# Gated cross-attention with position bias, then a gated product-key expert layer

A Trainium2 kernel in raw Bass, and a series of changes to it. Each change is traced through the code, then its result is given.

The kernel handles 64 tiles of 128 tokens on hand-placed SBUF buffers and the eight PSUM banks, and every order between engines is an explicit semaphore wait. A first loop normalises each tile of X, computes masked attention scores, exponentials and the gated residual, with PE, ScalarE and VectorE working on neighbouring tiles. The tiles are then normalised again and transposed into ZT, and 16 groups of four tiles are scored against the product keys. In that part VectorE finds the top eight entries, Pool builds candidate codes and weights, ScalarE copies PSUM results out, and PE turns codes and weights into token order. A last loop builds one-hot tables from the codes, runs the expert matmuls and stores the result two tiles at a time.

## The inputs

The reference program's inputs, by name, type and shape:

~~~text
x: float32 [128, 64, 128]
ctx_1024: float32 [128, 64, 128]
itok_BxS_8_8191: int32 [128, 64]
itok_BxS2_1_8191: int32 [128, 64]
mask_BxSxS2_if1: int32 [128, 64, 64]
g_xattn: float32 [1]
g_ffn: float32 [1]
L0_xattn_W_q: float32 [128, 128]
L0_xattn_W_k: float32 [128, 128]
L0_xattn_W_v: float32 [128, 128]
L0_xattn_W_o: float32 [128, 128]
L0_ffn_gamma: float32 [128]
L0_ffn_beta: float32 [128]
L0_ffn_w_q: float32 [2048, 128]
L0_ffn_keys: float32 [8, 32, 2, 128]
L0_ffn_key_in: float32 [1024, 128]
L0_ffn_key_out: float32 [1024, 128]
~~~

## The kernel

This version passes the check below. Parts that the changes do not touch are left out, as marked.

~~~python
import concourse.bass as bass
from concourse import mybir
from contextlib import ExitStack
import numpy as np
F32 = mybir.dt.float32
BF16 = mybir.dt.bfloat16
F16 = mybir.dt.float16
I32 = mybir.dt.int32
U16 = mybir.dt.uint16
ALU = mybir.AluOpType
ACT = mybir.ActivationFunctionType
AX = mybir.AxisListType
P = 128
B, S, D = 128, 64, 128
T = B * S // P
H, HD = 16, 8
HG = H // 4
HP = H // 2
XPIECE = 8
FH, NK, K8 = 8, 32, 8
LO = NK * NK // P
QROWS, KROWS = 9, 6
ROWS = QROWS + KROWS
G4 = 4
PAIRS = [(a, b) for a in range(K8) for b in range(K8) if (a + 1) * (b + 1) <= K8]
NC = len(PAIRS)
BLOCKS = [(0, slice(0, 1), slice(0, 8)), (8, slice(1, 2), slice(0, 4)), (12, slice(2, 4), slice(0, 2)),
          (16, slice(4, 8), slice(0, 1))]
HALF = P // 2
Q32 = P // 4
MASKED = -1.0e30
EPS = 1e-5
W_SCALE = 2.0 ** 14
W2_SCALE = 2.0 ** 11
QK_SCALE = 2.0 ** 4
SCORE = QK_SCALE ** 2
SLOPES = [float(np.float32((2.0 ** (-8.0 / H)) ** i)) for i in range(1, H + 1)]
def bf16_parts(v):
    out, rest = [], np.asarray(v, np.float32)
    for _ in range(3):
        top = (rest.view(np.uint32) & np.uint32(0xFFFF0000)).view(np.float32)
        out.append(top)
        rest = rest - top
    return out
def shape_constants():
    s = bf16_parts(-np.asarray(SLOPES, np.float32) * np.float32(SCORE))
    slope_rows = np.stack([np.repeat(s[j], S) for _ in range(3) for j in range(3)])
    of_batch = np.zeros((KROWS, P), np.float32)
    of_batch[0:3, 0:S] = 1.0
    of_batch[3:6, S:P] = 1.0
    copy = (np.arange(P) // HD) % 4
    low = -np.stack([copy >= 2, copy % 2 == 1], 1).astype(np.float32)
    return np.ascontiguousarray(slope_rows, np.float32), of_batch, np.ascontiguousarray(low)
def wait(eng, sem, value):
    if not (isinstance(value, int) and value <= 0):
        eng.wait_ge(sem, value)
def steps(eng, body, n, lead=2, tail=2):
    for i in range(lead):
        body(i, i // 2, i % 2)
    with eng.Fori(lead // 2, (n - tail) // 2) as j:
        for par in range(2):
            body(2 * j + par, j, par)
    for i in range(n - tail, n):
        body(i, i // 2, i % 2)
class Chain:
    def __init__(self, eng, sem, start=0):
        self.eng, self.sem, self.base, self.n = eng, sem, start, 0
    def at(self, base):
        self.base, self.n = base, 0
    def add(self, ins):
        self.n += 1
        ins.then_inc(self.sem, 1)
    def settle(self, but=0):
        wait(self.eng, self.sem, self.base + self.n - but)
    def link(self, ins):
        self.add(ins)
        self.settle()
def rows(ap, count):
    s = list(ap.shape)
    return ap.unsqueeze(len(s)).broadcast_to(s + [count])
def gated_block(nc, x, ctx, qpos, kpos, mask, g_x, g_f, wq, wk, wv, wo, gamma, beta, w_ffn, keys,
# ... lines 82 to 86 left out
    krows_d = nc.dram_tensor("krows_d", (B, 3, H * S), BF16, kind="Internal").ap()
    qrows_d = nc.dram_tensor("qrows_d", (B, 3, 3, S), BF16, kind="Internal").ap()
# ... lines 89 to 91 left out
    with es:
        def sb(name, shape, dt=F32):
            return es.enter_context(nc.sbuf_tensor(name, shape, dt))[:]
        def sem(name):
            return es.enter_context(nc.semaphore(name))
        X = sb("X", [P, T, D])
        ZT = sb("ZT", [P, T * P])
# ... lines 99 to 111 left out
        A = sb("A", [P, 2, P, HALF], F16)
        WORDS = 24576
        AR = sb("AR", [P, WORDS])
        def carver(area, total, start=0):
            at = [start]
            def carve(shape, dt=F32):
                n = int(np.prod(shape[1:]))
                words = n if dt in (F32, I32) else (n + 1) // 2
                v = area[0:shape[0], at[0]:at[0] + words]
                at[0] += (words + 7) // 8 * 8
                assert at[0] <= total, at[0]
                if dt != F32:
                    v = v.bitcast(dt)
                if len(shape) > 2:
                    names = "abcd"[:len(shape) - 1]
                    v = v.rearrange(f"p ({' '.join(names)}) -> p {' '.join(names)}",
                                    **{c: shape[1 + q] for q, c in enumerate(names)})
                return v
# ... lines 130 to 146 left out
        E = carve([P, H, S])
        ET = carve([P, HP, P])
# ... lines 149 to 191 left out
        wFull = carve([P, 2, P])
        carve, at = carver(AR, WORDS, shared)
        Bm = [carve([P, 2, 2, LO, P], F16) for _ in range(2)]
        oh = carve([P, 2, LO, P], F16)
        GG = [carve([P, LO, 2, P]) for _ in range(2)]
        p2 = [carve([P, LO, 2, Q32]) for _ in range(2)]
        Pt = [carve([P, LO, 2, Q32]) for _ in range(2)]
        yb = [carve([P, 2, D]) for _ in range(2)]
        PS = es.enter_context(nc.psum_tensor("PS", [P, 8, 512], F32))[:]
        in_w, in_p, in_m = (sem("in_" + n) for n in "wpm")
        in_x = [sem(f"in_x{n}") for n in range(T // XPIECE)]
        ids, zeros, const_rows, prep = sem("ids"), sem("zeros"), sem("const_rows"), sem("prep")
        w_T, w_T_sb, w2_ps, w2_sb, gates_ok = (sem(n) for n in ("w_T", "w_T_sb", "w2_ps", "w2_sb", "gates_ok"))
        parts_ok, parts_out, std_in, std_out = (sem(n) for n in ("parts_ok", "parts_out", "std_in", "std_out"))
        ctx_in = [sem(f"ctx_in{n}") for n in range(2)]
        rows_in = [sem(f"rows_in{n}") for n in range(2)]
        xn_ready, in_T, in_T_sb = sem("xn_ready"), sem("in_T"), sem("in_T_sb")
# ... lines 209 to 211 left out
        e_T, e_T_sb, av_ok, attn_ok = (sem(n) for n in ("e_T", "e_T_sb", "av_ok", "attn_ok"))
        attn_T, attn_T_sb, wo_ok, x2_ok, stat_ok = (
            sem(n) for n in ("attn_T", "attn_T_sb", "wo_ok", "x2_ok", "stat_ok"))
        dve0, dve1, dve2 = (sem(f"dve{n}") for n in range(3))
        z_ok, z_T, z_sb, z_stat, bn_ok = (sem(n) for n in ("z_ok", "z_T", "z_sb", "z_stat", "bn_ok"))
        xs_ok, sim_ps, sim_sb = (sem(n) for n in ("xs_ok", "sim_ps", "sim_sb"))
        idx_ok, val_ok, ccode_ok, planes_ok, diff_ok, exp_ok, rsum_ok = (
            sem(n) for n in ("idx_ok", "val_ok", "ccode_ok", "planes_ok", "diff_ok", "exp_ok", "rsum_ok"))
        picks_ok, picks_T, picks_sb, split_ok, hl_ok, w_ok, rest_ok, oh_zero = (
            sem(n) for n in ("picks_ok", "picks_T", "picks_sb", "split_ok", "hl_ok", "w_ok", "rest_ok", "oh_zero"))
        iota_ok = sem("iota_ok")
        picks_hot = sem("picks_hot")
        z_act, shift_ok = sem("z_act"), sem("shift_ok")
        a_ok, p_ps, p2_sb, pt_ok, g_ok = (sem(n) for n in ("a_ok", "p_ps", "p2_sb", "pt_ok", "g_ok"))
        o_ps, gel_sb, f_ps, y_ok = (sem(n) for n in ("o_ps", "gel_sb", "f_ps", "y_ok"))
        row_tile, poolc = sem("row_tile"), sem("poolc")
        oh_ok, lo_hot = sem("oh_ok"), sem("lo_hot")
        y_out = [sem(f"y_out{n}") for n in range(2)]
        def placed(gi, part):
            two = PS[:, 2 * (gi % 2):2 * (gi % 2) + 2, :].rearrange("p b n -> p (b n)")
            return two.rearrange("p (t a c l) -> p l a c t", a=2, c=2, l=LO)[:, :, :, part, :]
        block = es.enter_context(nc.Block())
        @block.sync
        def _(sp):
            sp.dma_start(posI[:, 0, :], qpos).then_inc(in_p, 16)
            sp.dma_start(posI[:, 1, :], kpos).then_inc(in_p, 16)
            sp.dma_start(srow_f, slope_rows).then_inc(in_p, 16)
            sp.dma_start(brow_f, of_batch).then_inc(in_p, 16)
            sp.dma_start(low, low_rows).then_inc(in_p, 16)
            for n, w in enumerate((wq, wk, wv, wo)):
                sp.dma_start(wnat[:, n, :], w).then_inc(in_w, 16)
            sp.dma_start(gates[:, 0:1], g_x.unsqueeze(0).broadcast_to([P, 1])).then_inc(in_w, 16)
            sp.dma_start(gates[:, 1:2], g_f.unsqueeze(0).broadcast_to([P, 1])).then_inc(in_w, 16)
            sp.dma_start(bn[:, 0:1], gamma.unsqueeze(1)).then_inc(in_w, 16)
            sp.dma_start(bn[:, 1:2], beta.unsqueeze(1)).then_inc(in_w, 16)
            sp.dma_start(wfn, w_ffn.rearrange("(m p) d -> p m d", p=P)).then_inc(in_w, 16)
            for a in range(2):
                sp.dma_start(keyn[:, a, :, :], keys[4 * a:4 * a + 4].rearrange("h k a d -> (h k) a d")).then_inc(in_w, 16)
            sp.dma_start(kinn, key_in.rearrange("(p l) d -> p l d", l=LO)).then_inc(in_w, 16)
            sp.dma_start(kout, key_out.rearrange("(p l) d -> p l d", l=LO)).then_inc(in_w, 16)
            for n in range(0, T, XPIECE):
                sp.dma_start(X[:, n:n + XPIECE, :], x_t[:, n:n + XPIECE, :]).then_inc(in_x[n // XPIECE], 16)
            sp.dma_start(maskI, mask_t).then_inc(in_m, 16)
            sp.wait_ge(parts_ok, 1)
            sp.dma_start(krows_d, kparts).then_inc(parts_out, 16)
            for b in range(3):
                sp.dma_start(qrows_d[:, :, b, :], qparts).then_inc(parts_out, 16)
            for par in range(2):
                sp.dma_start(lrow[par][QROWS:ROWS, :], brow_b).then_inc(const_rows, 16)
            sp.wait_ge(parts_out, 64)
            def load(i, j, par):
                wait(sp, in_T, i - 1)
                sp.dma_start(cb[par], ctx_t[i, :, :]).then_inc(ctx_in[par], 16)
                wait(sp, row_tile, 4 * i - 4)
                sp.dma_start(rrow[par][QROWS:ROWS, :], krows_t[i, :, :]).then_inc(rows_in[par], 16)
                sp.dma_start(lrow[par][0:QROWS, :].rearrange("r (c q) -> r c q", c=2), qrows_t[i, :, :, :]).then_inc(rows_in[par], 16)
            steps(sp, load, T)
            def store(p, j, par):
                wait(sp, y_ok, p + 1)
                sp.dma_start(out_t[:, bass.ds(2 * p, 2), :], yb[par]).then_inc(y_out[par], 16)
            steps(sp, store, T // 2)
            for par in range(2):
                sp.wait_ge(y_out[par], 16 * T // 4)
        @block.gpsimd
        def _(pool):
# ... lines 277 to 290 left out
            pool.iota(iota, pattern=[[1, P], [0, HALF]], base=0, channel_multiplier=0,
                      allow_small_or_imprecise_dtypes=True).then_inc(iota_ok, 1)
            pool.iota(iotaL, pattern=[[1, LO], [0, P]], base=0, channel_multiplier=0,
                      allow_small_or_imprecise_dtypes=True).then_inc(iota_ok, 1)
            pool.memset(planes, 0.0).then_inc(iota_ok, 1)
            pool.wait_ge(iota_ok, 3)
            def weight_rest(g):
                wait(pool, picks_sb, g + 1)
                pool.nop(nofuse=True)
                pool.tensor_tensor(wRest, wFull, w1[:, bass.ds(2 * g, 2), :], ALU.subtract).then_inc(rest_ok, 1)
            def candidates(g, first=False):
                if not first:
                    weight_rest(g - 1)
                wait(pool, idx_ok, G4 * g + G4)
                pool.nop(nofuse=True)
                pool.tensor_scalar(i8f[:, 0], i8[:, 0], float(NK), 1.0, ALU.mult, ALU.mult).then_inc(poolc, 1)
                pool.tensor_copy(i8f[:, 1], i8[:, 1]).then_inc(poolc, 1)
                wait(pool, poolc, 2 * g + 2)
                wait(pool, planes_ok, g)
                for at, ra, rb in BLOCKS:
                    na, nb = ra.stop - ra.start, rb.stop - rb.start
                    last = pool.tensor_tensor(ccode[:, :, at:at + na * nb].rearrange("p t (a b) -> p t a b", a=na),
                                              rows(i8f[:, 0, :, ra], nb),
                                              i8f[:, 1, :, rb].unsqueeze(2).broadcast_to([P, G4 * FH, na, nb]), ALU.add)
                last.then_inc(ccode_ok, 1)
                wait(pool, val_ok, g + 1)
                wait(pool, picks_ok, g)
                pool.tensor_tensor(wgt, val, rows(val[:, :, 0], K8), ALU.subtract).then_inc(diff_ok, 1)
                wait(pool, picks_hot, g + 1)
                wait(pool, ccode_ok, g + 1)
                pool.nop(nofuse=True)
                for c, (a, b) in enumerate(PAIRS):
                    k0 = (a + 1) * (b + 1) - 1
                    last = pool.tensor_tensor(planes[:, c, :, k0:K8], planes[:, c, :, k0:K8],
                                              rows(ccode[:, :, c], K8 - k0), ALU.mult)
                last.then_inc(planes_ok, 1)
                wait(pool, rsum_ok, g + 1)
                wait(pool, picks_T, g)
                pool.tensor_tensor(wnorm, wgt, rows(wsum, K8), ALU.mult).then_inc(picks_ok, 1)
            candidates(0, first=True)
            candidates(1)
            with pool.Fori(2, T // G4) as g:
                candidates(g)
            weight_rest(T // G4 - 1)
            pool.wait_ge(picks_T, T // G4)
            pool.wait_ge(split_ok, T // G4)
            pool.wait_ge(hl_ok, T // G4)
            pool.wait_ge(w_ok, T // G4)
            pool.memset(oh, 0.0).then_inc(oh_zero, 1)
            def lo_hots(p, buf, q):
                wait(pool, oh_ok, p + 1)
                wait(pool, p_ps, 4 * p + 2 * q - 6)
                pool.nop(nofuse=True)
                toks = slice(HALF * q, HALF * q + HALF)
                for part, w in enumerate((w1, w2)):
                    last = pool.tensor_tensor(Bm[buf][:, :, part, :, toks], oh[:, :, :, toks],
                                              w[:, bass.ds(p, 1), toks].unsqueeze(1).broadcast_to([P, 2, LO, HALF]), ALU.mult)
                last.then_inc(lo_hot, 1)
            def weigh(p, par, gi):
                wait(pool, pt_ok, 4 * p + gi + 1)
                wait(pool, gel_sb, 4 * p + 4)
                g = GG[par][:, :, :, Q32 * gi:Q32 * gi + Q32]
                pool.tensor_tensor(g, g, Pt[gi % 2], ALU.mult).then_inc(g_ok, 1)
            lo_hots(0, 0, 0)
            lo_hots(0, 0, 1)
# ... lines 356 to 367 left out
        def _(act):
            act.wait_ge(in_w, 16 * 13)
            act.activation(gates[:, 2:4], gates[:, 0:2], ACT.Tanh).then_inc(gates_ok, 1)
            act.wait_ge(std_in, 1)
            act.activation(lnt[:, 2, :], lnt[:, 1, :], ACT.Sqrt).then_inc(std_out, 1)
            def inputs_out(i):
                wait(act, in_T, i + 1)
                wait(act, v_ps, i)
                act.activation(xT, PS[:, 0, 0:P], ACT.Copy)
                src = PS[:, 0, P:2 * P].rearrange("p (b k) -> p b k", b=2)
                act.activation(cT, src.unsqueeze(2).broadcast_to([P, 2, 2, S]), ACT.Copy).then_inc(in_T_sb, 1)
            def q_high(i):
                wait(act, q_ps, i + 1)
                wait(act, row_tile, 4 * i)
                act.activation(Qp.rearrange("p a b -> p (a b)"), PS[:, 1, :], ACT.Copy).then_inc(q_hi, 1)
            def k_high(i):
                wait(act, k_ps, i + 1)
                wait(act, row_tile, 4 * i)
                act.activation(Kp.rearrange("p a b -> p (a b)"), PS[:, 2, :], ACT.Copy).then_inc(k_hi, 1)
            def v_out(i, par):
                wait(act, v_ps, i + 1)
                wait(act, av_ok, i - 1)
                for h2 in range(2):
                    r = slice(64 * h2, 64 * h2 + 64)
                    src = PS[r, 0, 256:512].rearrange("p (b h a d) -> p b h a d", b=2, h=HP, a=2)
                    last = act.activation(Vb[par][r, :, :, h2, 0:HD], src[:, :, :, h2, :], ACT.Copy)
                last.then_inc(v_sb, 1)
# ... lines 395 to 402 left out
            def step(i, j, par):
# ... lines 404 to 406 left out
                for n in range(2):
                    wait(act, shifted, 2 * i + n + 1)
                    act.activation(Ef[:, 512 * n:512 * n + 512], Ef[:, 512 * n:512 * n + 512], ACT.Exp,
                                   scale=1.0 / SCORE).then_inc(probs, 1)
                    if n == 0 and not last:
                        k_high(i + 1)
# ... lines 413 to 417 left out
                for n in range(2):
                    wait(act, e_T, 2 * i + n + 1)
                    act.activation(ETf[:, 512 * n:512 * n + 512], PS[:, 5 + n, :], ACT.Copy).then_inc(e_T_sb, 1)
                if not (isinstance(i, int) and i >= T - 2):
                    inputs_out(i + 2)
            def attn_out(i):
                wait(act, attn_T, i + 1)
                wait(act, wo_ok, i)
                act.activation(aT, PS[:, 1, 0:P], ACT.Copy).then_inc(attn_T_sb, 1)
            steps(act, step, T, lead=4)
            attn_out(T - 2)
            attn_out(T - 1)
            act.wait_ge(std_in, 2)
            act.activation(lnt[:, 2, :], lnt[:, 1, :], ACT.Sqrt).then_inc(std_out, 1)
            def normalise2(c, par):
                wait(act, z_T, c - 1)
                for k in range(2, 4):
                    i = 4 * c + k
                    last = act.activation(zb[par][:, k:k + 1, :], X[:, bass.ds(i, 1), :], ACT.Identity,
                                          bias=lnt[:, 0, bass.ds(i, 1)], scale=rstd[:, bass.ds(i, 1)])
                last.then_inc(z_act, 1)
            act.wait_ge(shift_ok, 1)
            normalise2(0, 0)
            def z_out(c, j, par):
                if not (isinstance(c, int) and c == T // 4 - 1):
                    normalise2(c + 1, 1 - par)
                wait(act, z_T, c + 1)
                act.activation(ZT[:, bass.ds(c * 512, 512)], PS[:, par, :], ACT.Copy).then_inc(z_sb, 1)
            steps(act, z_out, T // 4)
            act.wait_ge(std_in, 3)
            act.activation(bn[:, 7:8], bn[:, 4:5], ACT.Sqrt).then_inc(std_out, 1)
            act.wait_ge(bn_ok, 1)
            act.wait_ge(z_sb, T // 4)
            def picks_out(g):
                wait(act, picks_T, g + 1)
                wait(act, split_ok, g)
                wait(act, rest_ok, g)
                act.activation(codeT.rearrange("p a b -> p (a b)"), PS[:, 2, 0:256], ACT.Copy)
                weights = PS[:, 2, 256:512].rearrange("p (a b) -> p a b", a=2)
                act.activation(w1[:, bass.ds(2 * g, 2), :], weights, ACT.Copy, scale=W_SCALE)
                act.activation(wFull, weights, ACT.Copy, scale=W_SCALE).then_inc(picks_sb, 1)
            def lists_out(g):
                wait(act, split_ok, g + 1)
                act.activation(hi16[:, bass.ds(2 * g, 2), :], codeHL[:, 0], ACT.Copy)
                act.activation(lo16[:, bass.ds(2 * g, 2), :], codeHL[:, 1], ACT.Copy).then_inc(hl_ok, 1)
                wait(act, rest_ok, g + 1)
                act.activation(w2[:, bass.ds(2 * g, 2), :], wRest, ACT.Copy, scale=W2_SCALE).then_inc(w_ok, 1)
            def normed(i, par):
                wait(act, sim_ps, i - 1)
                act.activation(xs[par], ZT[:, bass.ds(i * P, P)], ACT.Identity, bias=bn[:, 6:7],
                               scale=bn[:, 5:6]).then_inc(xs_ok, 1)
            normed(0, 0)
            def exponentials(g):
                wait(act, diff_ok, g + 1)
                act.activation(wgt, wgt, ACT.Exp).then_inc(exp_ok, 1)
            def select(g, first=False, second=False, last=False):
                for k in range(G4):
                    i = G4 * g + k
                    if not (last and k == G4 - 1):
                        normed(i + 1, (k + 1) % 2)
                    wait(act, sim_ps, i + 1)
                    wait(act, idx_ok, i - 1)
                    act.activation(sim[k % 2].rearrange("p a h k -> p (a h k)"), PS[:, k % 2, :], ACT.Copy).then_inc(sim_sb, 1)
                    if not first:
                        if k == 1:
                            exponentials(g - 1)
                            if not second:
                                lists_out(g - 2)
                        if k == 3:
                            picks_out(g - 1)
            select(0, first=True)
            select(1, second=True)
            with act.Fori(2, T // G4 - 1) as g:
                select(g)
            select(T // G4 - 1, last=True)
            exponentials(T // G4 - 1)
            lists_out(T // G4 - 2)
            picks_out(T // G4 - 1)
            lists_out(T // G4 - 1)
            def second_part(p, gi):
                n = 4 * p + gi
                wait(act, p_ps, n + 1)
                wait(act, pt_ok, n - 1)
                act.activation(p2[gi % 2], placed(gi, 1),
                               ACT.Copy, scale=1.0 / W2_SCALE).then_inc(p2_sb, 1)
            def gelu(p, par, k):
                m = 4 * p + k
                wait(act, o_ps, m + 1)
                wait(act, f_ps, p - 1)
                act.activation(GG[par][:, 2 * k:2 * k + 2].rearrange("p l h t -> p (l h t)"), PS[:, 4 + k % 2, :],
                               ACT.Gelu).then_inc(gel_sb, 1)
# ... lines 509 to 512 left out
            def step2(p, j, par):
                second_part(p, 2)
                second_part(p, 3)
                if not (isinstance(p, int) and p == T // 2 - 1):
                    for k in range(4):
                        gelu(p + 1, 1 - par, k)
                    second_part(p + 1, 0)
                    second_part(p + 1, 1)
            steps(act, step2, T // 2)
        @block.tensor
        def _(pe):
            pe.wait_ge(ids, 6)
            pe.wait_ge(in_w, 16 * 13)
            for n in range(4):
                last = pe.transpose(PS[:, 0, n * P:n * P + P], wnat[:, n, :], idf)
# ... lines 528 to 543 left out
            def inputs_T(i, j, par):
                wait(pe, xn_ready, i + 1)
                wait(pe, ctx_in[par], 16 * (j + 1))
                wait(pe, v_sb, i)
                pe.transpose(PS[:, 0, 0:P], xnb[par], idf)
                pe.transpose(PS[:, 0, P:2 * P], cb[par], idf).then_inc(in_T, 1)
# ... lines 550 to 589 left out
            def probs_T(i):
                for n in range(2):
                    wait(pe, probs, 2 * i + n + 1)
                    wait(pe, e_T_sb, 2 * i + n - 1)
                    for c in range(4):
                        p = 4 * n + c
                        last = pe.transpose(PS[:, 5 + n, c * P:c * P + P],
                                            E[:, 2 * p:2 * p + 2, :].rearrange("p h k -> p (h k)"), idf)
                    last.then_inc(e_T, 1)
# ... lines 599 to 607 left out
            def attn_turn(i):
                wait(pe, attn_ok, i + 1)
                wait(pe, attn_T_sb, i)
                wait(pe, q_sb, min(i + 4, T) if isinstance(i, int) else i + 4)
                pe.transpose(PS[:, 1, 0:P], attn.rearrange("p h d -> p (h d)"), idf).then_inc(attn_T, 1)
            def attn_wo(i):
                wait(pe, attn_T_sb, i + 1)
                wait(pe, x2_ok, i)
                wait(pe, k_sb, min(i + 4, T) if isinstance(i, int) else i + 4)
                pe.matmul(PS[:, 2, 0:P], aT, WoT, start=True, stop=True).then_inc(wo_ok, 1)
            inputs_T(0, 0, 0)
            project(0)
# ... lines 620 to 636 left out
            attn_wo(T - 2)
            attn_turn(T - 1)
            attn_wo(T - 1)
            pe.wait_ge(x2_ok, T)
            def z_turn(c, j, par):
                wait(pe, z_ok, c + 1)
                wait(pe, z_act, c + 1)
                wait(pe, z_sb, c - 1)
                for k in range(4):
                    last = pe.transpose(PS[:, par, k * P:k * P + P], zb[par][:, k, :], idf)
                last.then_inc(z_T, 1)
            steps(pe, z_turn, T // 4)
            pe.wait_ge(z_sb, T // 4)
            pe.wait_ge(z_stat, T // 4)
            def picks_turn(g):
                wait(pe, picks_sb, g)
                wait(pe, planes_ok, g + 1)
                for q in range(2):
                    cols = slice(16 * q, 16 * q + 16)
                    for c in range(NC):
                        pe.matmul(PS[:, 2, q * P:q * P + P], planes[:, c, cols, :].rearrange("p a b -> p (a b)"), idh,
                                  start=(c == 0), stop=(c == NC - 1))
                wait(pe, picks_ok, g + 1)
                for q in range(2):
                    cols = slice(16 * q, 16 * q + 16)
                    last = pe.transpose(PS[:, 2, 256 + q * P:256 + q * P + P],
                                        wnorm[:, cols, :].rearrange("p a b -> p (a b)"), idf)
                last.then_inc(picks_T, 1)
            def sims(g, first=False):
                for k in range(G4):
                    i = G4 * g + k
                    wait(pe, xs_ok, i + 1)
                    wait(pe, sim_sb, i - 1)
                    pe.matmul(PS[:, k % 2, :], xs[k % 2], W2, start=True, stop=True).then_inc(sim_ps, 1)
                    if k == 3 and not first:
                        picks_turn(g - 1)
            sims(0, first=True)
            sims(1)
            with pe.Fori(2, T // G4) as g:
                sims(g)
            picks_turn(T // G4 - 1)
            pe.wait_ge(picks_sb, T // G4)
            def expert_in(p, par, k):
                m = 4 * p + k
                wait(pe, gel_sb, m - 1)
                for n in range(2):
                    last = pe.matmul(PS[:, 4 + k % 2, n * 256:n * 256 + 256], kinT[:, 2 * k + n, :],
                                     ZT[:, bass.ds(p * 256, 256)], start=True, stop=True)
                last.then_inc(o_ps, 1)
# ... lines 686 to 696 left out
            def expert_out(p, par):
                wait(pe, g_ok, 4 * p + 4)
                wait(pe, y_ok, p)
                for half in range(2):
                    for l in range(LO):
                        last = pe.matmul(PS[:, 6, half * P:half * P + P], GG[par][:, l, half, :], kout[:, l, :],
                                         start=(l == 0), stop=(l == LO - 1))
                last.then_inc(f_ps, 1)
# ... lines 705 to 721 left out
        def _(dve):
            ch = Chain(dve, dve0)
            def layernorm_scale(which, done):
                me, m2e, mo, m2o = (stats[:, :, n] for n in (1, 2, 4, 5))
                ch.add(dve.tensor_tensor(mean, me, mo, ALU.add))
                ch.add(dve.tensor_tensor(lnt[:, 0, :], me, mo, ALU.subtract))
                ch.add(dve.tensor_tensor(lnt[:, 1, :], m2e, m2o, ALU.add))
                ch.settle()
                ch.add(dve.tensor_scalar(mean, mean, 0.5, None, ALU.mult))
                ch.add(dve.tensor_tensor(lnt[:, 0, :], lnt[:, 0, :], lnt[:, 0, :], ALU.mult))
                ch.add(dve.tensor_scalar(lnt[:, 1, :], lnt[:, 1, :], 1.0 / D, EPS, ALU.mult, ALU.add))
                ch.settle()
                dve.scalar_tensor_tensor(lnt[:, 1, :], lnt[:, 0, :], 0.25, lnt[:, 1, :], ALU.mult, ALU.add).then_inc(std_in, 1)
                dve.wait_ge(std_out, done)
                ch.link(dve.reciprocal(rstd, lnt[:, 2, :]))
            dve.wait_ge(in_p, 80)
            ch.link(dve.tensor_copy(posF, posI))
            for h in range(H):
# ... lines 740 to 756 left out
            for n, (w, scale) in enumerate(((WqT, QK_SCALE / float(np.sqrt(HD))), (WkT, QK_SCALE))):
                for copy in range(4):
                    dve.tensor_scalar(w[:, :, :, copy, :], PS[:, 0, n * P:n * P + P].rearrange("p (r g d) -> p g r d", g=HG, r=4),
                                      scale, None, ALU.mult)
            dve.tensor_copy(WvT, PS[:, 0, 2 * P:3 * P])
            dve.tensor_copy(WoT, PS[:, 0, 3 * P:4 * P]).then_inc(w_T_sb, 1)
            dve.wait_ge(w_T, 2)
            dve.tensor_copy(keyT.rearrange("p a b k -> p (a b k)"), PS[:, 1, :]).then_inc(w_T_sb, 1)
            dve.wait_ge(w_T, 3)
            dve.tensor_copy(kinT.rearrange("p a b -> p (a b)"), PS[:, 2:4, :].rearrange("p a b -> p (a b)")).then_inc(w_T_sb, 1)
            dve.wait_ge(gates_ok, 1)
            ch.add(dve.tensor_scalar(gates[:, 3:4], gates[:, 3:4], 1.0 / W_SCALE, None, ALU.mult))
            for i in range(T):
                if i % XPIECE == 0:
                    dve.wait_ge(in_x[i // XPIECE], 16)
                dve.bn_stats(stats[:, i:i + 1, :], X[:, i:i + 1, :]).then_inc(stat_ok, 1)
            dve.wait_ge(w2_ps, 1)
            dve.tensor_copy(W2, PS[:, 4, :]).then_inc(w2_sb, 1)
            dve.wait_ge(stat_ok, T)
            layernorm_scale(0, 1)
            dve.wait_ge(in_m, 16)
            def normalise(i, par):
                wait(dve, in_T, i - 1)
                dve.tensor_scalar(xnb[par].unsqueeze(1), X[:, bass.ds(i, 1), :], mean[:, bass.ds(i, 1)], rstd[:, bass.ds(i, 1)],
                                  ALU.subtract, ALU.mult).then_inc(xn_ready, 1)
            def mask_term(i, par):
                wait(dve, row_tile, 4 * i - 4)
                dve.tensor_scalar(mb[par].unsqueeze(1), maskI[:, bass.ds(i, 1), :], 0.0, MASKED, ALU.is_equal,
                                  ALU.mult).then_inc(mask_ok, 1)
            def q_low(i):
                wait(dve, q_hi, i + 1)
                dve.scalar_tensor_tensor(Qp.rearrange("p a b -> p (a b)"), Qp.rearrange("p a b -> p (a b)"), low[:, 0:1],
                                         PS[:, 1, :], ALU.mult, ALU.add).then_inc(q_sb, 1)
            def k_low(i):
                wait(dve, k_hi, i + 1)
                dve.scalar_tensor_tensor(Kp.rearrange("p a b -> p (a b)"), Kp.rearrange("p a b -> p (a b)"), low[:, 1:2],
                                         PS[:, 2, :], ALU.mult, ALU.add).then_inc(k_sb, 1)
            def residual(i):
                wait(dve, wo_ok, i + 1)
                xi = X[:, bass.ds(i, 1), :]
                dve.scalar_tensor_tensor(xi, PS[:, 2, 0:P].unsqueeze(1), gates[:, 2:3], xi, ALU.mult,
                                         ALU.add).then_inc(x2_ok, 1)
                wait(dve, x2_ok, i + 1)
                dve.bn_stats(stats[:, bass.ds(i, 1), :], xi).then_inc(stat_ok, 1)
            normalise(0, 0)
            normalise(1, 1)
# ... lines 803 to 805 left out
            LINKS = 3
            link1 = Chain(dve, dve1)
            def step(i, j, par):
# ... lines 809 to 816 left out
                for n in range(2):
                    hs = slice(8 * n, 8 * n + 8)
                    dve.tensor_tensor(E[:, hs, :], s[:, hs, :], rows(smax[:, hs], S), ALU.subtract).then_inc(shifted, 1)
                if not (isinstance(i, int) and i == T - 1):
                    q_low(i + 1)
# ... lines 822 to 829 left out
            def attended(i):
                wait(dve, av_ok, i + 1)
                o = PS[:, 7, 0:144].rearrange("p (h e) -> p h e", e=HD + 1)
                link1.link(dve.tensor_scalar(den, o[:, :, HD], 1.0, None, ALU.add))
                link1.link(dve.reciprocal(den, den))
                wait(dve, attn_T, i)
                dve.tensor_tensor(attn, o[:, :, 0:HD], rows(den, HD), ALU.mult).then_inc(attn_ok, 1)
            steps(dve, step, T, lead=4)
            link1.at(LINKS * T - 2)
            attended(T - 1)
            residual(T - 2)
            residual(T - 1)
            dve.wait_ge(stat_ok, 2 * T)
            layernorm_scale(1, 2)
            dve.scalar_tensor_tensor(lnt[:, 0, :], mean, -1.0, rstd, ALU.mult, ALU.mult).then_inc(shift_ok, 1)
            def normalise2(c, par):
                wait(dve, z_T, c - 1)
                for k in range(2):
                    i = 4 * c + k
                    last = dve.tensor_scalar(zb[par][:, k:k + 1, :], X[:, bass.ds(i, 1), :], mean[:, bass.ds(i, 1)],
                                             rstd[:, bass.ds(i, 1)], ALU.subtract, ALU.mult)
                last.then_inc(z_ok, 1)
            normalise2(0, 0)
            def step1b(c, j, par):
                if not (isinstance(c, int) and c == T // 4 - 1):
                    normalise2(c + 1, 1 - par)
                wait(dve, z_sb, c + 1)
                dve.bn_stats(stats[:, bass.ds(c, 1), :], ZT[:, bass.ds(c * 512, 512)]).then_inc(z_stat, 1)
            steps(dve, step1b, T // 4)
            dve.wait_ge(z_stat, T // 4)
            ch.link(dve.bn_aggr(bn[:, 2:4], stats[:, 0:T // 4, :].rearrange("p a b -> p (a b)")))
            dve.tensor_scalar(bn[:, 4:5], bn[:, 3:4], EPS, None, ALU.add).then_inc(std_in, 1)
            dve.wait_ge(std_out, 3)
            ch.link(dve.reciprocal(bn[:, 4:5], bn[:, 7:8]))
# ... lines 864 to 866 left out
            dve.wait_ge(iota_ok, 3)
            link2 = Chain(dve, dve2)
            def split(g):
                wait(dve, picks_sb, g + 1)
                wait(dve, hl_ok, g)
                dve.tensor_scalar(codeHL[:, 0], codeT, 3, None, ALU.logical_shift_right)
                dve.tensor_scalar(codeHL[:, 1], codeT, LO - 1, None, ALU.bitwise_and).then_inc(split_ok, 1)
            def pick(k):
                for h in range(FH):
                    last = dve.max_index(pk[:, k * FH + h, :], val[:, k * FH + h, :], cand[k % 2][:, h])
                link2.add(last)
            def decode(g):
                wait(dve, picks_T, g)
                link2.settle()
                for c, (a, b) in enumerate(PAIRS):
                    k0 = (a + 1) * (b + 1) - 1
                    last = dve.tensor_scalar(planes[:, c, :, k0:K8], pk[:, :, k0:K8], float(c), None, ALU.is_equal)
                last.then_inc(picks_hot, 1)
                wait(dve, exp_ok, g + 1)
                wait(dve, picks_ok, g)
                link2.add(dve.tensor_reduce(wsum, wgt, AX.X, ALU.add))
            def select(g, first=False):
                for k in range(G4):
                    i = G4 * g + k
                    par = k % 2
                    wait(dve, sim_sb, i + 1)
                    dve.nop(nofuse=True)
                    for a in range(2):
                        for h in range(FH):
                            last = dve.max(s8[par][:, a, h, :], sim[par][:, a, h, :])
                    link2.add(last)
                    if not (first and k == 0):
                        link2.settle(but=1)
                        dve.nop(nofuse=True)
                        pick((k - 1) % G4)
                        link2.settle(but=1)
                    else:
                        link2.settle()
                    for at, ra, rb in BLOCKS:
                        na, nb = ra.stop - ra.start, rb.stop - rb.start
                        last = dve.tensor_tensor(cand[par][:, :, at:at + na * nb].rearrange("p h (a b) -> p h a b", a=na),
                                                 rows(s8[par][:, 0, :, ra], nb),
                                                 s8[par][:, 1, :, rb].unsqueeze(2).broadcast_to([P, FH, na, nb]), ALU.add)
                    link2.add(last)
                    if k == 0:
                        wait(dve, ccode_ok, g)
                        dve.nop(nofuse=True)
                    for a in range(2):
                        for h in range(FH):
                            last = dve.max_index(i8[:, a, k * FH + h, :], s8[par][:, a, h, :], sim[par][:, a, h, :])
                    last.then_inc(idx_ok, 1)
                    if k == 0 and not first:
                        decode(g - 1)
                    link2.settle()
                    if k == 0:
                        wait(dve, diff_ok, g)
                    dve.nop(nofuse=True)
                    for h in range(FH):
                        last = dve.max(val[:, k * FH + h, :], cand[par][:, h])
                    link2.add(last)
                    if k == G4 - 1:
                        link2.settle()
                        dve.sem_inc(val_ok, 1)
                    if k == 0 and not first:
                        dve.reciprocal(wsum, wsum).then_inc(rsum_ok, 1)
                    if k == 3 and not first:
                        split(g - 1)
            EACH = 4 * G4 + 1
            link2.at(0)
            select(0, first=True)
            assert link2.n == EACH - 2, link2.n
            link2.at(EACH - 2)
            select(1)
            with dve.Fori(2, T // G4) as g:
                link2.at(g * EACH - 2)
                select(g)
                assert link2.n == EACH, link2.n
            link2.at(EACH * (T // G4) - 2)
            link2.settle()
            pick(G4 - 1)
            decode(T // G4 - 1)
            link2.settle()
            dve.reciprocal(wsum, wsum).then_inc(rsum_ok, 1)
            split(T // G4 - 1)
            dve.wait_ge(hl_ok, T // G4)
            dve.wait_ge(oh_zero, 1)
            def hi_hots(p, q):
                wait(dve, p_ps, 4 * p + 2 * q - 2)
                src = hi16[:, bass.ds(p, 1), HALF * q:HALF * q + HALF]
                for n in range(2):
                    v = slice(64 * n, 64 * n + 64)
                    last = dve.tensor_tensor(A[:, q, v, :], src.broadcast_to([P, 64, HALF]), iota[:, v, :], ALU.is_equal)
                last.then_inc(a_ok, 1)
            def joined(p, gi):
                n = 4 * p + gi
                wait(dve, p2_sb, n + 1)
                wait(dve, g_ok, n - 1)
                dve.tensor_tensor(Pt[gi % 2], placed(gi, 0), p2[gi % 2], ALU.add).then_inc(pt_ok, 1)
            def finish(p, j, par):
                wait(dve, f_ps, p + 1)
                wait(dve, y_out[par], 16 * j)
                dve.scalar_tensor_tensor(yb[par], PS[:, 6, 0:256].rearrange("p (a d) -> p a d", a=2), gates[:, 3:4],
                                         X[:, bass.ds(2 * p, 2), :], ALU.mult, ALU.add).then_inc(y_ok, 1)
            def lo_ones(p):
                wait(dve, lo_hot, 2 * p)
                for half in range(2):
                    r = slice(64 * half, 64 * half + 64)
                    last = dve.tensor_tensor(oh[r, half], lo16[r, bass.ds(p, 1), :].broadcast_to([64, LO, P]), iotaL[r],
                                             ALU.is_equal)
                last.then_inc(oh_ok, 1)
# ... lines 977 to 994 left out
_INS = ["x", "ctx_1024", "itok_BxS_8_8191", "itok_BxS2_1_8191", "mask_BxSxS2_if1", "g_xattn", "g_ffn", "L0_xattn_W_q",
        "L0_xattn_W_k", "L0_xattn_W_v", "L0_xattn_W_o", "L0_ffn_gamma", "L0_ffn_beta", "L0_ffn_w_q", "L0_ffn_keys",
        "L0_ffn_key_in", "L0_ffn_key_out"]
def kernel(**inputs):
# ... lines 999 to 1003 left out
    for name, a in given:
        a = np.ascontiguousarray(a)
        arrays[f"in_{name}"] = a
        args.append(nc.dram_tensor(f"in_{name}", a.shape, mybir.dt.from_np(a.dtype), kind="ExternalInput").ap())
    args.append(nc.dram_tensor("out_0", (B, S, D), F32, kind="ExternalOutput").ap())
# ... lines 1009 to 1012 left out
~~~

## The check

Each version is built for the chip and then run in the instruction-level simulator with its race detector on. The run must end, and the outputs must be finite and agree with the reference within bounds. A version can fail by a data race (a PSUM bank conflict among them), a semaphore race, a deadlock, NaN or inf, wrong values, a read of memory that it has not written, or a refusal by the build. The simulator fills memory that was never written with NaN and refuses most reads of bytes that still belong to an earlier tile.

## Change 1, to the kernel above

~~~diff
--- before.py
+++ after.py
@@ -16,7 +16,6 @@
 H, HD = 16, 8
 HG = H // 4
 HP = H // 2
-XPIECE = 8
 FH, NK, K8 = 8, 32, 8
 LO = NK * NK // P
 QROWS, KROWS = 9, 6
@@ -198,8 +197,7 @@
         Pt = [carve([P, LO, 2, Q32]) for _ in range(2)]
         yb = [carve([P, 2, D]) for _ in range(2)]
         PS = es.enter_context(nc.psum_tensor("PS", [P, 8, 512], F32))[:]
-        in_w, in_p, in_m = (sem("in_" + n) for n in "wpm")
-        in_x = [sem(f"in_x{n}") for n in range(T // XPIECE)]
+        in_x, in_w, in_p, in_m = (sem("in_" + n) for n in "xwpm")
         ids, zeros, const_rows, prep = sem("ids"), sem("zeros"), sem("const_rows"), sem("prep")
         w_T, w_T_sb, w2_ps, w2_sb, gates_ok = (sem(n) for n in ("w_T", "w_T_sb", "w2_ps", "w2_sb", "gates_ok"))
         parts_ok, parts_out, std_in, std_out = (sem(n) for n in ("parts_ok", "parts_out", "std_in", "std_out"))
@@ -221,7 +219,6 @@
             sem(n) for n in ("picks_ok", "picks_T", "picks_sb", "split_ok", "hl_ok", "w_ok", "rest_ok", "oh_zero"))
         iota_ok = sem("iota_ok")
         picks_hot = sem("picks_hot")
-        z_act, shift_ok = sem("z_act"), sem("shift_ok")
         a_ok, p_ps, p2_sb, pt_ok, g_ok = (sem(n) for n in ("a_ok", "p_ps", "p2_sb", "pt_ok", "g_ok"))
         o_ps, gel_sb, f_ps, y_ok = (sem(n) for n in ("o_ps", "gel_sb", "f_ps", "y_ok"))
         row_tile, poolc = sem("row_tile"), sem("poolc")
@@ -231,6 +228,7 @@
             two = PS[:, 2 * (gi % 2):2 * (gi % 2) + 2, :].rearrange("p b n -> p (b n)")
             return two.rearrange("p (t a c l) -> p l a c t", a=2, c=2, l=LO)[:, :, :, part, :]
         block = es.enter_context(nc.Block())
+        XPIECE = 8
         @block.sync
         def _(sp):
             sp.dma_start(posI[:, 0, :], qpos).then_inc(in_p, 16)
@@ -250,7 +248,7 @@
             sp.dma_start(kinn, key_in.rearrange("(p l) d -> p l d", l=LO)).then_inc(in_w, 16)
             sp.dma_start(kout, key_out.rearrange("(p l) d -> p l d", l=LO)).then_inc(in_w, 16)
             for n in range(0, T, XPIECE):
-                sp.dma_start(X[:, n:n + XPIECE, :], x_t[:, n:n + XPIECE, :]).then_inc(in_x[n // XPIECE], 16)
+                sp.dma_start(X[:, n:n + XPIECE, :], x_t[:, n:n + XPIECE, :]).then_inc(in_x, 16)
             sp.dma_start(maskI, mask_t).then_inc(in_m, 16)
             sp.wait_ge(parts_ok, 1)
             sp.dma_start(krows_d, kparts).then_inc(parts_out, 16)
@@ -429,18 +427,7 @@
             attn_out(T - 1)
             act.wait_ge(std_in, 2)
             act.activation(lnt[:, 2, :], lnt[:, 1, :], ACT.Sqrt).then_inc(std_out, 1)
-            def normalise2(c, par):
-                wait(act, z_T, c - 1)
-                for k in range(2, 4):
-                    i = 4 * c + k
-                    last = act.activation(zb[par][:, k:k + 1, :], X[:, bass.ds(i, 1), :], ACT.Identity,
-                                          bias=lnt[:, 0, bass.ds(i, 1)], scale=rstd[:, bass.ds(i, 1)])
-                last.then_inc(z_act, 1)
-            act.wait_ge(shift_ok, 1)
-            normalise2(0, 0)
             def z_out(c, j, par):
-                if not (isinstance(c, int) and c == T // 4 - 1):
-                    normalise2(c + 1, 1 - par)
                 wait(act, z_T, c + 1)
                 act.activation(ZT[:, bass.ds(c * 512, 512)], PS[:, par, :], ACT.Copy).then_inc(z_sb, 1)
             steps(act, z_out, T // 4)
@@ -640,7 +627,6 @@
             pe.wait_ge(x2_ok, T)
             def z_turn(c, j, par):
                 wait(pe, z_ok, c + 1)
-                wait(pe, z_act, c + 1)
                 wait(pe, z_sb, c - 1)
                 for k in range(4):
                     last = pe.transpose(PS[:, par, k * P:k * P + P], zb[par][:, k, :], idf)
@@ -766,12 +752,12 @@
             dve.tensor_copy(kinT.rearrange("p a b -> p (a b)"), PS[:, 2:4, :].rearrange("p a b -> p (a b)")).then_inc(w_T_sb, 1)
             dve.wait_ge(gates_ok, 1)
             ch.add(dve.tensor_scalar(gates[:, 3:4], gates[:, 3:4], 1.0 / W_SCALE, None, ALU.mult))
-            for i in range(T):
-                if i % XPIECE == 0:
-                    dve.wait_ge(in_x[i // XPIECE], 16)
-                dve.bn_stats(stats[:, i:i + 1, :], X[:, i:i + 1, :]).then_inc(stat_ok, 1)
             dve.wait_ge(w2_ps, 1)
             dve.tensor_copy(W2, PS[:, 4, :]).then_inc(w2_sb, 1)
+            dve.wait_ge(in_x, 16 * T // XPIECE)
+            with dve.Fori(0, T // 2) as j:
+                for par in range(2):
+                    dve.bn_stats(stats[:, bass.ds(2 * j + par, 1), :], X[:, bass.ds(2 * j + par, 1), :]).then_inc(stat_ok, 1)
             dve.wait_ge(stat_ok, T)
             layernorm_scale(0, 1)
             dve.wait_ge(in_m, 16)
@@ -841,10 +827,9 @@
             residual(T - 1)
             dve.wait_ge(stat_ok, 2 * T)
             layernorm_scale(1, 2)
-            dve.scalar_tensor_tensor(lnt[:, 0, :], mean, -1.0, rstd, ALU.mult, ALU.mult).then_inc(shift_ok, 1)
             def normalise2(c, par):
                 wait(dve, z_T, c - 1)
-                for k in range(2):
+                for k in range(4):
                     i = 4 * c + k
                     last = dve.tensor_scalar(zb[par][:, k:k + 1, :], X[:, bass.ds(i, 1), :], mean[:, bass.ds(i, 1)],
                                              rstd[:, bass.ds(i, 1)], ALU.subtract, ALU.mult)
~~~

The change counts all loads of X on one semaphore in_x, runs the first bn_stats pass in a Fori loop after W2 is copied, and has VectorE's normalise2 write all four slices of zb in place of a split with ScalarE. Two things are to be checked: whether the wait on in_x covers every piece of X before bn_stats reads it, and whether z_ok alone orders all of zb[par] before z_turn.

`X` is loaded by T // XPIECE = 64 // 8 = 8 DMAs, each with `.then_inc(in_x, 16)`, so in_x ends at 8 × 16 = 128. VectorE waits once, with `dve.wait_ge(in_x, 16 * T // XPIECE)`, which is also 128. The Trainium skill's page "DMA: Bandwidth & Descriptors" states that only the full count shows that all data has landed. Here 128 is the full count of all eight, in whatever order they finish. The loop then makes 32 trips of two `bn_stats`, covers slices 0 to 63 and adds 64 to stat_ok, the value `dve.wait_ge(stat_ok, T)` asks for.

`normalise2` writes slices 0 to 3 of `zb[par]` on VectorE, and the increment of z_ok sits on the fourth. VectorE's queue is strict FIFO and the increment fires on completion, so z_ok >= c + 1 covers all four when `z_turn(c)` transposes them. ScalarE writes no zb any more, and the waits on z_act and shift_ok went with their increments. Reuse is held by `wait(dve, z_T, c - 1)`: `z_turn(c - 2)` has read this buffer.

Verdict: it passes the check.

Result: the version passed the check.

## Change 2, on top of change 1

~~~diff
--- before.py
+++ after.py
@@ -752,12 +752,11 @@
             dve.tensor_copy(kinT.rearrange("p a b -> p (a b)"), PS[:, 2:4, :].rearrange("p a b -> p (a b)")).then_inc(w_T_sb, 1)
             dve.wait_ge(gates_ok, 1)
             ch.add(dve.tensor_scalar(gates[:, 3:4], gates[:, 3:4], 1.0 / W_SCALE, None, ALU.mult))
+            for i in range(T):
+                dve.wait_ge(in_x, 16 * (i // XPIECE + 1))
+                dve.bn_stats(stats[:, i:i + 1, :], X[:, i:i + 1, :]).then_inc(stat_ok, 1)
             dve.wait_ge(w2_ps, 1)
             dve.tensor_copy(W2, PS[:, 4, :]).then_inc(w2_sb, 1)
-            dve.wait_ge(in_x, 16 * T // XPIECE)
-            with dve.Fori(0, T // 2) as j:
-                for par in range(2):
-                    dve.bn_stats(stats[:, bass.ds(2 * j + par, 1), :], X[:, bass.ds(2 * j + par, 1), :]).then_inc(stat_ok, 1)
             dve.wait_ge(stat_ok, T)
             layernorm_scale(0, 1)
             dve.wait_ge(in_m, 16)
~~~

The change replaces the Fori loop of bn_stats by an unrolled loop, placed before the copy of W2, that waits on in_x for 16 more at each piece of X. Two things are to be checked: whether stat_ok reaches T only after all of stats that layernorm_scale reads is written, and whether in_x at 16 * (i // XPIECE + 1) means that the piece holding X[:, i] has landed.

The loop runs i from 0 to 63. Each `bn_stats` writes one slice of stats and adds 1 to stat_ok, and `dve.wait_ge(stat_ok, T)` asks for 64 before `layernorm_scale(0, 1)`. The copy of W2 in between touches neither stats nor X, so stats is fully written there.

SP issues the eight DMAs of X one after another with no wait between them, and all eight add to the same in_x. For i = 0 to 7 VectorE waits for in_x >= 16. The Trainium skill's page "DMA: Bandwidth & Descriptors" states that a DMA's 16 consists of separate increments from engines that finish independently, and that a threshold shared by DMAs in flight can be filled by a later one's early increments. Fifteen increments from the first piece and one from the second make 16 while part of `X[:, 0:8, :]` has yet to land. Any of the later seven can supply the missing count, so the first wait does not single out its piece. The same holds for 32 to 112; only 128 is a total. `bn_stats` can read X before it has arrived, on the chip as well.

Verdict: it fails with a semaphore race.

Result: the version failed with a semaphore race.

~~~text
SemaphoreRace: DVE (I-3551) waits for semaphore $100 in_x >= 16, which can be met by SP (I-70) (incremented it to 16) and also by SP (I-77) (incremented it to 128): on hardware the wait may pass after either.
~~~

## Change 3, on top of change 1

~~~diff
--- before.py
+++ after.py
@@ -218,7 +218,7 @@
         picks_ok, picks_T, picks_sb, split_ok, hl_ok, w_ok, rest_ok, oh_zero = (
             sem(n) for n in ("picks_ok", "picks_T", "picks_sb", "split_ok", "hl_ok", "w_ok", "rest_ok", "oh_zero"))
         iota_ok = sem("iota_ok")
-        picks_hot = sem("picks_hot")
+        picked, picks_hot = sem("picked"), sem("picks_hot")
         a_ok, p_ps, p2_sb, pt_ok, g_ok = (sem(n) for n in ("a_ok", "p_ps", "p2_sb", "pt_ok", "g_ok"))
         o_ps, gel_sb, f_ps, y_ok = (sem(n) for n in ("o_ps", "gel_sb", "f_ps", "y_ok"))
         row_tile, poolc = sem("row_tile"), sem("poolc")
@@ -314,9 +314,14 @@
                 wait(pool, val_ok, g + 1)
                 wait(pool, picks_ok, g)
                 pool.tensor_tensor(wgt, val, rows(val[:, :, 0], K8), ALU.subtract).then_inc(diff_ok, 1)
+                wait(pool, picked, g + 1)
+                wait(pool, picks_T, g)
+                pool.nop(nofuse=True)
+                for c, (a, b) in enumerate(PAIRS):
+                    k0 = (a + 1) * (b + 1) - 1
+                    last = pool.tensor_scalar(planes[:, c, :, k0:K8], pk[:, :, k0:K8], float(c), 1.0, ALU.is_equal, ALU.mult)
+                last.then_inc(picks_hot, 1)
                 wait(pool, picks_hot, g + 1)
-                wait(pool, ccode_ok, g + 1)
-                pool.nop(nofuse=True)
                 for c, (a, b) in enumerate(PAIRS):
                     k0 = (a + 1) * (b + 1) - 1
                     last = pool.tensor_tensor(planes[:, c, :, k0:K8], planes[:, c, :, k0:K8],
@@ -859,14 +864,11 @@
             def pick(k):
                 for h in range(FH):
                     last = dve.max_index(pk[:, k * FH + h, :], val[:, k * FH + h, :], cand[k % 2][:, h])
-                link2.add(last)
-            def decode(g):
-                wait(dve, picks_T, g)
-                link2.settle()
-                for c, (a, b) in enumerate(PAIRS):
-                    k0 = (a + 1) * (b + 1) - 1
-                    last = dve.tensor_scalar(planes[:, c, :, k0:K8], pk[:, :, k0:K8], float(c), None, ALU.is_equal)
-                last.then_inc(picks_hot, 1)
+                if k == G4 - 1:
+                    last.then_inc(picked, 1)
+                else:
+                    link2.add(last)
+            def weight_sums(g):
                 wait(dve, exp_ok, g + 1)
                 wait(dve, picks_ok, g)
                 link2.add(dve.tensor_reduce(wsum, wgt, AX.X, ALU.add))
@@ -882,9 +884,11 @@
                     link2.add(last)
                     if not (first and k == 0):
                         link2.settle(but=1)
+                        if k == 1:
+                            wait(dve, planes_ok, g)
                         dve.nop(nofuse=True)
                         pick((k - 1) % G4)
-                        link2.settle(but=1)
+                        link2.settle(but=0 if k == 0 else 1)
                     else:
                         link2.settle()
                     for at, ra, rb in BLOCKS:
@@ -901,7 +905,7 @@
                             last = dve.max_index(i8[:, a, k * FH + h, :], s8[par][:, a, h, :], sim[par][:, a, h, :])
                     last.then_inc(idx_ok, 1)
                     if k == 0 and not first:
-                        decode(g - 1)
+                        weight_sums(g - 1)
                     link2.settle()
                     if k == 0:
                         wait(dve, diff_ok, g)
@@ -916,24 +920,25 @@
                         dve.reciprocal(wsum, wsum).then_inc(rsum_ok, 1)
                     if k == 3 and not first:
                         split(g - 1)
-            EACH = 4 * G4 + 1
+            EACH = 4 * G4
             link2.at(0)
             select(0, first=True)
-            assert link2.n == EACH - 2, link2.n
-            link2.at(EACH - 2)
+            assert link2.n == EACH - 1, link2.n
+            link2.at(EACH - 1)
             select(1)
             with dve.Fori(2, T // G4) as g:
-                link2.at(g * EACH - 2)
+                link2.at(g * EACH - 1)
                 select(g)
                 assert link2.n == EACH, link2.n
-            link2.at(EACH * (T // G4) - 2)
+            link2.at(EACH * (T // G4) - 1)
             link2.settle()
             pick(G4 - 1)
-            decode(T // G4 - 1)
+            weight_sums(T // G4 - 1)
             link2.settle()
             dve.reciprocal(wsum, wsum).then_inc(rsum_ok, 1)
             split(T // G4 - 1)
             dve.wait_ge(hl_ok, T // G4)
+            dve.wait_ge(picked, T // G4)
             dve.wait_ge(oh_zero, 1)
             def hi_hots(p, q):
                 wait(dve, p_ps, 4 * p + 2 * q - 2)
~~~

The change moves the comparison of pk with each code from VectorE to Pool, signals the last pick of a group on a new semaphore picked, and renumbers link2. Two things are to be checked: whether Pool's writes of ccode are complete when its multiply into planes reads them after the wait on picks_hot, and whether each link2.settle waits for the count its operands need now that pick(G4 - 1) increments picked.

Pool writes the four blocks of ccode, then wgt, then the compares into planes; the last compare raises picks_hot to g + 1, and the multiply waits for that. The Trainium skill's "GPSIMD Engine Reference" states that a core starts an instruction once it has finished its share of the one before, and that completion needs all eight cores. A completed last compare therefore puts every core past its ccode blocks. pk is held too: `picked` follows all four picks, and the next pick(0) waits for planes_ok.

A group adds 4 to link2 at k == 0 (maxima, cand, reduce, val) and 4 at each later k (maxima, pick, cand, val): 16, which is EACH. Group 0 lacks the reduce and has 15, so group g starts at 16g - 1 and the tail at 255. `settle(but=1)` before a pick omits only the maxima, so val and cand are complete. After it, at k == 0 the maxima are the newest count and `but=0` covers them; at later k the pick is newest and `but=1` still covers them.

Verdict: it passes the check.

Result: the version passed the check.

## Change 4, on top of change 3

~~~diff
--- before.py
+++ after.py
@@ -885,7 +885,7 @@
                     if not (first and k == 0):
                         link2.settle(but=1)
                         if k == 1:
-                            wait(dve, planes_ok, g)
+                            wait(dve, picks_hot, g)
                         dve.nop(nofuse=True)
                         pick((k - 1) % G4)
                         link2.settle(but=0 if k == 0 else 1)
~~~

The change makes VectorE wait on picks_hot instead of planes_ok before the k == 1 pick of each group. Two things are to be checked: whether picks_hot at g means that Pool has finished reading the previous group's pk before pick(0) overwrites it, and whether every other VectorE write that follows is ordered after Pool's reads without the wait on planes_ok.

In `candidates(g - 1)` Pool reads pk only in the compares, `pool.tensor_scalar(planes[:, c, :, k0:K8], pk[:, :, k0:K8], ...)`. The last of them raises picks_hot to g on completion, which takes all eight Pool cores. The multiply after it reads planes and ccode, not pk. So picks_hot >= g, awaited at k == 1 of `select(g)`, means that the old pk has been read for the last time when pick(0) overwrites it. The count is reachable: the compares need picked g, given by pick(3) at k == 0, and picks_T g - 1.

The multiply can still be running as VectorE goes on, but it touches planes and ccode, and VectorE's select, pick and weight_sums write neither. Pool's reads of VectorE's other results keep their own waits: i8 is rewritten after ccode_ok g, val after diff_ok g, and wsum in `weight_sums(g)` after picks_ok g. PE's `picks_turn` waits for planes_ok itself. Before the expert phase VectorE stands at `dve.wait_ge(oh_zero, 1)`, which Pool raises by an instruction behind its last multiply.

Verdict: it passes the check.

Result: the version passed the check.
